# A change to a kernel

A Trainium2 kernel in raw Bass. Each change is traced through the code before it is run; then its result is given, and at the end why.

## The inputs

From the reference program:

~~~python
kernel_name = 'mk_lm_tower_d1_tok_ids1024_r4_2e9097'
~~~

The reference program's inputs, by name, type and shape:

~~~text
x: int32 [8, 512]
L0_tok_freqs: float32 [18]
L0_tok_W: float32 [256, 36]
L0_tok_b: float32 [256]
L0_tok_pad_embed: float32 [256]
L0_attn_w_qkv: float32 [768, 256]
L0_attn_w_out: float32 [256, 256]
L0_ffn_W_fc: float32 [1024, 256]
L0_ffn_ln_w: float32 [1024]
L0_ffn_ln_b: float32 [1024]
L0_ffn_W_proj: float32 [256, 1024]
~~~

## The kernel

This version passes the check below. Parts that the changes do not touch are left out, as marked.

~~~python
import concourse.bass as bass
from concourse import mybir
from contextlib import ExitStack
F32 = mybir.dt.float32
BF16 = mybir.dt.bfloat16
F16 = mybir.dt.float16
I32 = mybir.dt.int32
ALU = mybir.AluOpType
ACT = mybir.ActivationFunctionType
AX = mybir.AxisListType
P = 128
NSEQ, TILES = 8, 4
SEQ = TILES * P
D, HID = 256, 1024
HEADS, HD = 16, 16
GROUPS, GH = 4, 4
KD = D // P
HC = HID // P
NFREQ = 18
FEAT = 2 * NFREQ + 2
NT = NSEQ * TILES
TICKS = 11
SLOTS = 6
ROWS = SLOTS * HD
MROWS = 3
LOOP = (2, 5)
LN_EPS = 1e-5
EPS = 1e-6
TWO_PI = 6.283185307179586
MAGIC = 1.5 * 2.0 ** 23
NEG = -1.0e30
PI_A = round(TWO_PI * 2 ** 9) / 2 ** 9
PI_B = round((TWO_PI - PI_A) * 2 ** 27) / 2 ** 27
PI_C = TWO_PI - PI_A - PI_B
MAX_CHUNKS = [(0, 0, 4), (1, 0, 2), (1, 2, 2)] + [(2, h, 1) for h in range(GH)] + [(3, h, 1) for h in range(GH)]
SCORE_CHUNKS = [(0, h, 1) for h in range(GH)] + [(1, h, 1) for h in range(GH)] + [(2, 0, 2), (2, 2, 2), (3, 0, 4)]
LAST_CHUNK = [3, 7, 9, 10]
P_OFF = [0, 4 * SEQ, 4 * SEQ + 4 * 384, 4 * SEQ + 4 * 384 + 4 * 256]
P_LEN = 4 * (512 + 384 + 256 + 128)
ZT_TICK = {0: 0, 1: 1, 2: 2, 3: 3, 5: 4, 6: 5, 7: 6, 8: 7}
BANK_ORDER = ([(0, n) for n in ("down0", "attn", "attnT0", "attnT1", "proj0", "proj1")]
              + [(1, n) for n in ("down1", "attn", "gamma", "xT0", "xT1")]
              + [(2, n) for n in ("attn", "bias")]
              + [(3, n) for n in ("zT0", "zT1", "zT2", "zT3", "attn", "zT4", "zT5", "zT6", "zT7")])
def within(s, lo, hi):
    return lo <= s <= hi if isinstance(s, int) else lo < hi
def early(s):
    return isinstance(s, int) and s < 0
def at_most(n, most):
    return min(n, most) if isinstance(n, int) else n
def bank_present(s, g, name):
    if name in ("gamma", "bias"):
        return s == 0
    if name == "attn":
        return (1 <= s <= NSEQ) if g == 0 else (0 <= s < NSEQ)
    if name.startswith("down"):
        return 2 <= s <= NSEQ + 1
    return 1 <= s <= NSEQ
def bank_use(s, g, name):
    at = s if isinstance(s, int) else LOOP[0]
    n = sum(bank_present(x, gg, nm) for x in range(at) for gg, nm in BANK_ORDER)
    n += sum(bank_present(at, gg, nm) for gg, nm in BANK_ORDER[:BANK_ORDER.index((g, name))])
    if isinstance(s, int):
        return n
    each = sum(bank_present(LOOP[0], gg, nm) for gg, nm in BANK_ORDER)
    return s * each + (n - LOOP[0] * each)
def score_fill(s, g):
    if isinstance(s, int):
        return TICKS * min(max(4 * s + g, 0), NT) + 2 * TILES * min(max(s - 1 + (g > 2), 0), NSEQ)
    return (TICKS * 4 + 2 * TILES) * s + (TICKS * g + 2 * TILES * (-1 + (g > 2)))
def score_fill_at(s, g):
    return score_fill(s, g) + (2 * TILES if g == 2 and within(s, 1, NSEQ) else 0)
def layer_program(nc, x, freqs, tokw, tokb, tokpad, wqkv, wout, wfc, wproj, lnw, lnw_row, lnb,
                  rope_cos, rope_sin, ident_d, ident_d_b, tri_d, out):
    with ExitStack() as ctx:
        def sb(name, shape, dt):
            return ctx.enter_context(nc.sbuf_tensor(name, shape, dt))
        def pb(name):
            return ctx.enter_context(nc.psum_tensor(name, [P, 512], F32))
        def sem(name):
            return ctx.enter_context(nc.semaphore(name))
        feat_scr = nc.dram_tensor("feat_scr", [NSEQ, TILES, FEAT, P], F32, kind="Internal").ap()
        part_scr = nc.dram_tensor("part_scr", [NSEQ, 3, 4, P, SEQ], BF16, kind="Internal").ap()
        v_scr = nc.dram_tensor("v_scr", [NSEQ, P, TILES, HEADS, 2 * HD], F32, kind="Internal").ap()
        resid = sb("resid", [P, NSEQ, TILES, D], F32)
# ... lines 86 to 91 left out
        gelu = sb("gelu", [P, TILES, HID], F32)
        y_hi = sb("y_hi", [P, HC, SEQ], F16)
        y_lo = sb("y_lo", [P, HC, SEQ], F16)
        y_sb = sb("y_sb", [P, SEQ], F32)
        w_qkv = sb("w_qkv", [P, KD, 3 * D], F32)
        w_out = sb("w_out", [P, KD, D], F32)
        w_up = sb("w_up", [P, KD, HID], F16)
        w_down = sb("w_down", [P, HC, D], F16)
# ... lines 100 to 107 left out
        xn_t = sb("xn_t", [P, D], F32)
# ... lines 109 to 118 left out
        attn = sb("attn", [P, TILES, D], F32)
        attn_t = sb("attn_t", [P, KD, SEQ], F32)
# ... lines 121 to 123 left out
        out_sb = sb("out_sb", [P, 2, 2, D], F32)
# ... lines 125 to 131 left out
        lnw_c, lnb_c, lnw_s = sb("lnw_c", [P, HC], F32), sb("lnb_c", [P, HC], F32), sb("lnw_s", [P, HC], F32)
        w_max, w_rmax = sb("w_max", [P, 1], F32), sb("w_rmax", [P, 1], F32)
# ... lines 134 to 148 left out
        qk_bank = pb("qk_bank")
        out_bank = pb("out_bank")
        x_in, weights_in, w3_in = sem("x_in"), sem("weights_in"), sem("w3_in")
# ... lines 152 to 159 left out
        xnT_ps, xnT_sb, qk_ps, v_ps, v_kept = sem("xnT_ps"), sem("xnT_sb"), sem("qk_ps"), sem("v_ps"), sem("v_kept")
# ... lines 161 to 166 left out
        max_split, maxT_ps, maxT_sb = sem("max_split"), sem("maxT_ps"), sem("maxT_sb")
# ... lines 168 to 170 left out
        bank_full, bank_read = sem("bank_full"), sem("bank_read")
        ln2_hop, ln2_var, ln2_rstd, ln2_done = sem("ln2_hop"), sem("ln2_var"), sem("ln2_rstd"), sem("ln2_done")
        biased, x_hi_done = sem("biased"), sem("x_hi_done")
        ln3_hop, ln3_var, ln3_rstd, z_done = sem("ln3_hop"), sem("ln3_var"), sem("ln3_rstd"), sem("z_done")
        y_kept, y_hi_done, y_lo_done = sem("y_kept"), sem("y_hi_done"), sem("y_lo_done")
        stored = [sem("stored0"), sem("stored1")]
        def wait(eng, s, n):
            if not isinstance(n, int) or n > 0:
                eng.wait_ge(s, n)
        def apart(eng, passed):
            eng.sem_inc(passed, 1)
        def walk(eng, step):
            for s in range(-2, LOOP[0]):
                for g in range(4):
                    step(s, g)
            with eng.Fori(LOOP[0], LOOP[1]) as s:
                for g in range(4):
                    step(s, g)
            for s in range(LOOP[1], NSEQ + 2):
                for g in range(4):
                    step(s, g)
        def embed_bank(s, g):
            return pv_bank if early(s if g else s - 1) else qk_bank
        def ahead(s, g, lead):
            return (s, g + lead) if g + lead < 4 else (s + 1, g + lead - 4)
        block = ctx.enter_context(nc.Block())
        @block.sync
        def _(sp):
# ... lines 199 to 212 left out
            def step(s, g):
                T = 4 * s + g
# ... lines 215 to 244 left out
                    if within(q, 1, NSEQ):
                        sp.wait_ge(pv_done, 4 * T)
                    sp.dma_start(v_cur[:, r, :, :, :], v_scr[q, :, :, r * GH:(r + 1) * GH, :]).then_inc(v_in[r], 16)
                if g < 2 and within(s, 2, NSEQ + 1):
                    sp.wait_ge(bank_read, bank_use(s, g, f"down{g}") + 1)
                    sp.dma_start(out[s - 2, 2 * g:2 * g + 2].rearrange("t p d -> p t d"), out_sb[:, g, :, :]).then_inc(stored[g], 16)
            for i in range(2):
                sp.dma_start(feat_cur[0:FEAT, i, :], feat_scr[0, i]).then_inc(feat_in[i], 16)
            walk(sp, step)
# ... lines 254 to 256 left out
        def _(pool):
# ... lines 258 to 260 left out
            def pow_half(dst, src, var, rstd, n):
                pool.wait_ge(var, n)
                pool.tensor_tensor(dst, src, m_half[:, 0:dst.shape[1]], ALU.pow).then_inc(rstd, 1)
            def diagonal(s, g, kt, T):
                pool.wait_ge(score_read, score_fill_at(s, g) + LAST_CHUNK[kt] + 1)
                apart(pool, pool_passed)
                n = P * (TILES - kt)
                v = probs[:, P_OFF[kt]:P_OFF[kt] + GH * n].rearrange("p (h q) -> p h q", h=GH)[:, :, 0:P]
                pool.affine_select(out=v, in_=v, compare_op=ALU.is_ge, fill=0.0, base=0,
                                   pattern=[[0, GH], [1, P]], channel_multiplier=-1).then_inc(diag_done, 1)
            def step(s, g):
                T = 4 * s + g
# ... lines 273 to 283 left out
                    pow_half(rs1[:, :], ve1[:, :], ln1_var, ln1_rstd, n + 1)
                if score:
                    diagonal(s, g, 0, T)
                if tile:
                    pool.wait_ge(rope_terms, n)
                    wait(pool, qkT_ps, n - 1)
                    pool.tensor_tensor(roped[:, :], rope_a[:, :], rope_b[:, :], ALU.add).then_inc(rope_done, 1)
                if not early(s) and nxt:
                    pow_half(rs1[:, :], ve1[:, :], ln1_var, ln1_rstd, n + 1)
                if score:
                    diagonal(s, g, 1, T)
                if g == 1 and within(s, 1, NSEQ):
                    pool.wait_ge(ln2_done, 4 * s)
                    if isinstance(s, int) and s == 1:
                        pool.wait_ge(bank_read, bank_use(0, 2, "bias") + 1)
# ... lines 299 to 303 left out
                                       parts[1][:, :, g * P:(g + 1) * P], ALU.subtract).then_inc(part_c, 1)
                if score:
                    diagonal(s, g, 2, T)
            pow_half(rs1[:, :], ve1[:, :], ln1_var, ln1_rstd, 1)
            walk(pool, step)
        @block.scalar
        def _(act):
# ... lines 311 to 325 left out
            def exp_chunk(s, g, i, T):
                kt, h, nh = SCORE_CHUNKS[i]
                n = P * (TILES - kt)
                fill = score_fill_at(s, g) + i
                act.wait_ge(score_full, fill + 1)
                if i in (0, 4, 8, 10):
                    wait(act, pv_done, 4 * (T - 1) + kt + 1)
                a = P_OFF[kt] + h * n
                act.activation(probs[:, a:a + nh * n], score_bank[(g + i) % 2][:, 0:nh * n], ACT.Exp).then_inc(score_read, 1)
            def keep_residual(s, g, n):
                act.wait_ge(embedded, n)
                act.activation(resid[:, s + 2, g, :], embed_bank(s, g)[:, 0:D], ACT.Copy).then_inc(resid_kept, 1)
            def step(s, g):
                T = 4 * s + g
# ... lines 340 to 349 left out
                for t in range(TICKS):
# ... lines 351 to 357 left out
                        if within(mq if mr else mq - 1, 0, NSEQ):
                            act.wait_ge(rows_in[(mr - 1) % 4], 16 * ((mq if mr else mq - 1) + 1))
                        act.activation(max_rows[:, :], qk_bank[0:3 * GH * TILES, 0:P // 2].bitcast(BF16), ACT.Copy).then_inc(maxT_sb, 1)
                    if t == (2 if early(s) else 6) and nxt:
                        keep_residual(*ahead(s, g, 1), n + 1)
                    if t == 3 and within(s if g else s - 1, 0, NSEQ - 1):
                        act.wait_ge(pv_done, 4 * T)
                        act.activation(o_sb[:, :], pv_bank[:, :], ACT.Copy).then_inc(o_kept, 1)
                    if g == 0 and t in (6, 7) and outp:
                        act.wait_ge(bank_full, bank_use(s, g, f"attnT{t - 6}") + 1)
                        act.activation(attn_t[:, t - 6, :], out_bank[:, :], ACT.Copy).then_inc(bank_read, 1)
                    if g == 1 and t in (6, 8) and outp:
                        i = (t - 6) // 2
                        act.wait_ge(bank_full, bank_use(s, g, f"xT{i}") + 1)
                        act.activation(x_hi[:, 2 * i:2 * i + 2, :, :].rearrange("p a c n -> p (a c n)"), out_bank[:, :], ACT.Copy).then_inc(x_hi_done, 1)
                    if t == 5 and tile:
                        act.wait_ge(v_ps, n)
                        if g == 0:
                            wait(act, parts_out, 64 * (s + 2))
                        act.activation(v_stage[:, g, :, 0:HD], tile_bank[:, 0:D].rearrange("p (h e) -> p h e", e=HD), ACT.Copy).then_inc(v_kept, 1)
                    if g == 3 and t in ZT_TICK and outp:
                        c = ZT_TICK[t]
                        act.wait_ge(bank_full, bank_use(s, g, f"zT{c}") + 1)
                        wait(act, y_lo_done, HC * (s - 1) + c)
                        act.activation(y_sb[:, :], out_bank[:, :], ACT.Copy, scale=lnw_s[:, c:c + 1]).then_inc(bank_read, 1)
                    if t == 7 and tile:
                        act.wait_ge(qkT_ps, n)
                        act.activation(parts[0][:, :, g * P:(g + 1) * P], tile_bank[:, :].rearrange("p (c t) -> p c t", c=4), ACT.Copy).then_inc(part_a, 1)
            keep_residual(-2, 0, 1)
            walk(act, step)
        @block.vector
        def _(dve):
            def hop(sm, n, instruction):
                instruction.then_inc(sm, 1)
                dve.wait_ge(sm, n)
            def maximum_chunk(s, g, i, T):
                block_, h, nh = MAX_CHUNKS[i]
                n = P * (block_ + 1)
                use = TICKS * (T + 2) + i
                dve.wait_ge(max_full, use + 1)
                dve.tensor_reduce(out=neg_max[:, h:h + nh, block_], in_=max_bank[(g + i) % 2][:, 0:nh * n].rearrange("p (h k) -> p h k", h=nh),
                                  axis=AX.X, op=ALU.max, negate=True).then_inc(max_read, 1)
            def norm1_variance(s, g, n):
                dve.wait_ge(resid_kept, n)
                k = 2 * (n - 1)
                apart(dve, dve_passed)
                hop(ln1_hop, k + 1, dve.bn_stats(st1[:, :], resid[:, s + 2, g, :]))
                apart(dve, dve_passed)
                hop(ln1_hop, k + 2, dve.bn_aggr(mv1[:, :], st1[:, :]))
                dve.tensor_scalar(ve1[:, :], mv1[:, 1:2], LN_EPS, None, ALU.add).then_inc(ln1_var, 1)
            def norm1(s, g, n):
                dve.wait_ge(ln1_rstd, n)
                wait(dve, xnT_ps, n - 1)
                dve.tensor_scalar(xn[:, :], resid[:, s + 2, g, :], mv1[:, 0:1], rs1[:, :], ALU.subtract, ALU.mult).then_inc(ln1_done, 1)
            def step(s, g):
                T = 4 * s + g
# ... lines 414 to 444 left out
                    hop(bank_read, bank_use(0, 2, "bias") + 1, dve.tensor_copy(bias_row[:, :], out_bank[:, 0:D]))
                for t in range(TICKS):
                    if maxi and start + t < TICKS:
                        maximum_chunk(s, g, start + t, T)
                    if t == (2 if early(s) else 7) and nxt:
                        norm1_variance(*ahead(s, g, 1), n + 1)
                    if g == 0 and t == 0 and within(s, 2, NSEQ + 1) or g == 1 and t == 1 and within(s, 2, NSEQ + 1):
                        dve.wait_ge(bank_full, bank_use(s, g, f"down{g}") + 1)
                        dve.wait_ge(biased, s - 1)
                        if within(s, 3, NSEQ + 2):
                            dve.wait_ge(stored[g], 16 * (s - 2))
                        dve.scalar_tensor_tensor(out_sb[:, g, :, :], out_bank[:, :].rearrange("p (t d) -> p t d", t=2), w_max[:, :],
                                                 resid[:, s - 2, 2 * g:2 * g + 2, :], ALU.mult, ALU.add).then_inc(bank_read, 1)
                    if t == (5 if early(s) else 9) and nxt:
                        norm1(*ahead(s, g, 1), n + 1)
                    if t == 8 and tile:
                        dve.wait_ge(part_a, n)
                        wait(dve, part_c, n - 1)
                        hop(rest_done, n, dve.tensor_tensor(rest[:, :].rearrange("p (c t) -> p c t", c=4), tile_bank[:, :].rearrange("p (c t) -> p c t", c=4),
                                                            parts[0][:, :, g * P:(g + 1) * P], ALU.subtract))
                        dve.tensor_copy(parts[1][:, :, g * P:(g + 1) * P], rest[:, :].rearrange("p (c t) -> p c t", c=4)).then_inc(part_b, 1)
                    if t == 5 and within(s if g else s - 1, 0, NSEQ - 1):
                        pg = (g - 1) % 4
                        dve.wait_ge(bank_full, bank_use(s, g, "attn") + 1)
                        if g == 1:
                            wait(dve, bank_full, bank_use(s, 0, "attnT1") + 1 if not isinstance(s, int) or s >= 1 else 0)
                        o = out_bank[:, :].rearrange("p (t h e) -> p t h e", t=TILES, h=GH)
                        hop(den_hop, T, dve.reciprocal(r_den[:, :, :], o[:, :, :, HD]))
                        dve.tensor_tensor(attn[:, :, pg * 64:pg * 64 + 64].rearrange("p t (h e) -> p t h e", h=GH), o[:, :, :, 0:HD],
                                          r_den[:, :, :].unsqueeze(3).broadcast_to([P, TILES, GH, HD]), ALU.mult).then_inc(bank_read, 1)
                    if t in (0, 9) and within(s if t else s, 1, NSEQ) and (g == 0 and t == 9 or g == 1 and t == 0):
                        i = 0 if t else 1
                        dve.wait_ge(bank_full, bank_use(s, 0, f"proj{i}") + 1)
                        r2 = resid[:, s - 1, 2 * i:2 * i + 2, :]
                        dve.tensor_tensor(r2, out_bank[:, :].rearrange("p (t d) -> p t d", t=2), r2, ALU.add).then_inc(bank_read, 1)
                    if g == 1 and t == 1 and outp:
                        dve.wait_ge(bank_read, bank_use(s, 0, "proj1") + 1)
                        apart(dve, dve_passed)
                        for u in range(TILES):
                            dve.bn_stats(st2[:, u, :], resid[:, s - 1, u, :]).then_inc(ln2_hop, 1)
# ... lines 485 to 487 left out
                            dve.bn_aggr(mv2[:, u, :], st2[:, u, :]).then_inc(ln2_hop, 1)
                        dve.wait_ge(ln2_hop, 8 * s)
                        dve.tensor_scalar(ve2[:, :], mv2[:, :, 1], LN_EPS, None, ALU.add).then_inc(ln2_var, 1)
                    if g == 1 and t == 4 and outp:
                        dve.wait_ge(ln2_rstd, s)
                        for u in range(TILES):
                            dve.tensor_scalar(xn2[:, u, :], resid[:, s - 1, u, :], mv2[:, u, 0:1], rs2[:, u:u + 1], ALU.subtract, ALU.mult).then_inc(ln2_done, 1)
                    if g == 1 and t in (6, 8) and outp:
                        i = (t - 6) // 2
                        dve.wait_ge(x_hi_done, 2 * (s - 1) + i + 1)
                        dve.tensor_tensor(x_lo[:, 2 * i:2 * i + 2, :, :].rearrange("p a c n -> p (a c n)"), out_bank[:, :],
                                          x_hi[:, 2 * i:2 * i + 2, :, :].rearrange("p a c n -> p (a c n)"), ALU.subtract).then_inc(bank_read, 1)
                    if t == 4 and tile:
                        dve.wait_ge(qk_ps, n)
                        wait(dve, rope_done, n - 1)
                        if isinstance(n, int) and n == 1:
# ... lines 504 to 511 left out
                        u = t - 1
                        dve.wait_ge(ln3_rstd, s)
                        dve.tensor_scalar(gelu[:, u, :], gelu[:, u, :], mv3[:, u, 0:1], rs3[:, u:u + 1], ALU.subtract, ALU.mult).then_inc(z_done, 1)
                    if g == 3 and t in ZT_TICK and outp:
                        c = ZT_TICK[t]
                        k = bank_use(s, g, f"zT{c}") + 1
                        dve.wait_ge(bank_read, k)
                        hop(y_hi_done, HC * (s - 1) + c + 1, dve.tensor_copy(y_hi[:, c, :], y_sb[:, :]))
                        dve.tensor_tensor(y_lo[:, c, :], y_sb[:, :], y_hi[:, c, :], ALU.subtract).then_inc(y_lo_done, 1)
                if isinstance(s, int) and s == 0:
                    constants(g)
            def constants(g):
                if g == 0:
                    wf, wp = wfc_f.rearrange("p c n -> p (c n)"), wproj_f.rearrange("p c n -> p (c n)")
                    dve.tensor_reduce(out=abs_sum[:, 0:1], in_=wf, axis=AX.X, op=ALU.add, apply_absolute_value=True)
                    dve.tensor_reduce(out=abs_sum[:, 1:2], in_=wp, axis=AX.X, op=ALU.add, apply_absolute_value=True).then_inc(abs_done, 1)
                    hop(const_hop, 2, dve.tensor_reduce(out=w_max[:, :], in_=lnw_bc, axis=AX.X, op=ALU.max, apply_absolute_value=True))
                    hop(const_hop, 3, dve.tensor_scalar(w_max[:, :], w_max[:, :], 1e-30, None, ALU.max))
                    hop(const_hop, 4, dve.reciprocal(w_rmax[:, :], w_max[:, :]))
                    dve.tensor_scalar(lnw_s[:, :], lnw_c[:, :], w_rmax[:, :], None, ALU.mult)
                    dve.tensor_copy(lnb_wide, lnb_c[:, :].unsqueeze(2).broadcast_to([P, HC, P])).then_inc(down_ready, 1)
                if g == 1:
                    dve.wait_ge(bank_full, bank_use(0, 1, "gamma") + 1)
                    n_w = float(D * HID)
                    hop(const_hop, 5, dve.tensor_scalar(tau[:, :], out_bank[:, 0:2], 0.5 / n_w, 0.5 * EPS, ALU.mult, ALU.add))
                    hop(bank_read, bank_use(0, 1, "gamma") + 1, dve.tensor_scalar(ntau[:, :], out_bank[:, 0:2], -0.5 / n_w, -0.5 * EPS, ALU.mult, ALU.add))
                if g in (1, 2):
                    i = g - 1
                    w = (wfc_f, wproj_f)[i].rearrange("p c n -> p (c n)")
                    hop(const_hop, 6 + 2 * i, dve.tensor_scalar(below, w, ntau[:, i:i + 1], None, ALU.is_lt))
                    hop(const_hop, 7 + 2 * i, dve.scalar_tensor_tensor(w, w, tau[:, i:i + 1], below, ALU.is_gt, ALU.subtract))
                    dve.tensor_copy((w_up, w_down)[i][:, :, :].rearrange("p c n -> p (c n)"), w).then_inc(down_ready, 1)
            def angles():
                k = [0]
                def th(instruction):
                    k[0] += 1
                    hop(trig_hop, k[0], instruction)
# ... lines 549 to 583 left out
        def _(pe):
# ... lines 585 to 591 left out
            def bank(s, g, name):
                use = bank_use(s, g, name)
                wait(pe, bank_read, use)
                return use
            def maximum_chunk(s, g, i, T):
                block_, h, nh = MAX_CHUNKS[i]
                q, r = ahead(s, g, 2)
                n = P * (block_ + 1)
                use = TICKS * (T + 2) + i
                if i == 0:
                    pe.wait_ge(packs_in[r], 96 * (q + 1))
                    pe.wait_ge(thresholds, 2)
                wait(pe, max_read, use - 1)
                dst = max_bank[(g + i) % 2]
                for j in range(nh):
                    o = (h + j) * SEQ
                    pe.matmul(dst[:, j * n:(j + 1) * n], q_pack[0:ROWS, r, o + block_ * P:o + (block_ + 1) * P],
                              k_pack[0:ROWS, r, o:o + n], start=True, stop=False)
                    last = pe.matmul(dst[:, (j + 1) * n - P:(j + 1) * n], ident_b[:, :], tri[:, :], start=False, stop=True)
                last.then_inc(max_full, 1)
            def score_chunk(s, g, i, T):
                kt, h, nh = SCORE_CHUNKS[i]
                n = P * (TILES - kt)
                if i == 0:
                    pe.wait_ge(rows_in[g], 16 * (s + 1))
                wait(pe, score_read, score_fill_at(s, g) + i - 1)
                dst = score_bank[(g + i) % 2]
                for j in range(nh):
                    o = (h + j) * SEQ + kt * P
                    last = pe.matmul(dst[:, j * n:(j + 1) * n], k_pack[:, g, o:o + P], q_pack[:, g, o:o + n], start=True, stop=True)
                last.then_inc(score_full, 1)
            def values(s, g, kt, T):
                pe.wait_ge(diag_done, 4 * T + kt + 1)
                if kt == 0:
                    pe.wait_ge(v_in[g], 16 * (s + 1))
                    wait(pe, o_kept, T)
                n = P * (TILES - kt)
                for h in range(GH):
                    last = pe.matmul(pv_bank[32 * h:32 * h + 32, kt * P:SEQ], v_cur[:, g, kt, h, :],
                                     probs[:, P_OFF[kt] + h * n:P_OFF[kt] + (h + 1) * n], start=(kt == 0), stop=(kt == 3))
                last.then_inc(pv_done, 1)
# ... lines 633 to 642 left out
                        last = pe.matmul(score_bank[b % 2][:, :], x_part[:, u, c, :], w_up[:, c, half * 512:half * 512 + 512], start=(k == 0), stop=(k == 3))
                        k += 1
                last.then_inc(score_full, 1)
            def down_pair(s, g):
                use = bank(s, g, f"down{g}")
                pe.wait_ge(y_lo_done, HC * (s - 1))
                for j in range(2):
                    u = 2 * g + j
                    k = 0
                    for c in range(HC):
                        for y_part in (y_hi, y_lo):
                            last = pe.matmul(out_bank[:, j * D:(j + 1) * D], y_part[:, c, u * P:(u + 1) * P], w_down[:, c, :], start=(k == 0), stop=(k == 2 * HC - 1))
                            k += 1
                last.then_inc(bank_full, 1)
            def embed(s, g, n):
                pe.wait_ge(feat_in[g], 16 * (s + 3))
                if embed_bank(s, g) is qk_bank:
                    pe.wait_ge(rope_terms, n - 1)
                else:
                    wait(pe, resid_kept, n - 1)
                pe.matmul(embed_bank(s, g)[:, 0:D], feat_cur[:, g % 2, :], w_tok[:, :], start=True, stop=True).then_inc(embedded, 1)
            def step(s, g):
                T = 4 * s + g
# ... lines 666 to 680 left out
                for t in range(TICKS):
# ... lines 682 to 686 left out
                        values(ps_, pg, 2, T - 1)
                    if t == 2 and before:
                        values(ps_, pg, 3, T - 1)
                    if g == 0 and t == 0 and within(s, 2, NSEQ + 1) or g == 1 and t == 1 and within(s, 2, NSEQ + 1):
                        down_pair(s, g)
                    if t == 1 and tile:
                        pe.wait_ge(ln1_done, n)
                        wait(pe, rope_terms, n - 1)
# ... lines 695 to 703 left out
                        pe.transpose(qk_bank[0:3 * GH * TILES, 0:P // 2].bitcast(BF16), max_parts[:, :, :, :].rearrange("p a h t -> p (a h t)"), ident_b[:, :]).then_inc(maxT_ps, 1)
                    if t == (1 if early(s) else 6) and nxt:
                        embed(*ahead(s, g, 1), n + 1)
                    if t == 4 and before:
                        pe.wait_ge(o_kept, T)
                        bank(s, g, "attn")
                        for u in range(TILES):
                            last = pe.transpose(out_bank[:, u * P:(u + 1) * P], o_sb[:, u * P:(u + 1) * P], ident[:, :])
                        last.then_inc(bank_full, 1)
                    if t == 3 and tile:
                        pe.wait_ge(xnT_sb, n)
                        if isinstance(n, int) and n == 1:
                            pe.wait_ge(weights_in, 16 * 9)
                        if within(mq, 0, NSEQ - 1):
                            pe.wait_ge(maxT_sb, T + 2)
                        for c in range(KD):
                            last = pe.matmul(qk_bank[:, :], xn_t[:, c * P:(c + 1) * P], w_qkv[:, c, 0:2 * D], start=(c == 0), stop=(c == KD - 1))
                        last.then_inc(qk_ps, 1)
                    if t == 4 and tile:
                        wait(pe, rest_done, n - 1)
                        for c in range(KD):
                            last = pe.matmul(tile_bank[:, 0:D], xn_t[:, c * P:(c + 1) * P], w_qkv[:, c, 2 * D:3 * D], start=(c == 0), stop=(c == KD - 1))
                        last.then_inc(v_ps, 1)
                    if t == 6 and score:
                        values(s, g, 0, T)
                    if t == 10 and score:
                        values(s, g, 1, T)
                    if g == 0 and t in (6, 7) and outp:
                        c = t - 6
                        bank(s, g, f"attnT{c}")
                        for u in range(TILES):
                            last = pe.transpose(out_bank[:, u * P:(u + 1) * P], attn[:, u, c * P:(c + 1) * P], ident[:, :])
                        last.then_inc(bank_full, 1)
                    if g == 0 and t in (8, 10) and outp:
                        i = (t - 8) // 2
                        bank(s, g, f"proj{i}")
                        for j in range(2):
                            u = 2 * i + j
                            for c in range(KD):
                                last = pe.matmul(out_bank[:, j * D:(j + 1) * D], attn_t[:, c, u * P:(u + 1) * P], w_out[:, c, :], start=(c == 0), stop=(c == KD - 1))
                        last.then_inc(bank_full, 1)
                    if g == 1 and t in (6, 8) and outp:
                        i = (t - 6) // 2
                        if i == 0:
                            pe.wait_ge(ln2_done, 4 * s)
                        bank(s, g, f"xT{i}")
                        for j in range(2):
                            for c in range(KD):
                                last = pe.transpose(out_bank[:, (2 * j + c) * P:(2 * j + c + 1) * P], xn2[:, 2 * i + j, c * P:(c + 1) * P], ident[:, :])
                        last.then_inc(bank_full, 1)
                    if g == 3 and t in ZT_TICK and outp:
                        c = ZT_TICK[t]
                        if c == 0:
                            pe.wait_ge(z_done, 4 * s)
                        bank(s, g, f"zT{c}")
                        for u in range(TILES):
                            last = pe.transpose(out_bank[:, u * P:(u + 1) * P], gelu[:, u, c * P:(c + 1) * P], ident[:, :])
                        last.then_inc(bank_full, 1)
                    if t == 7 and tile:
                        pe.wait_ge(rope_done, n)
                        pe.wait_ge(v_kept, n)
                        for c in range(4):
# ... lines 766 to 780 left out
INPUTS = ["x", "freqs", "tokw", "tokb", "tokpad", "wqkv", "wout", "wfc", "wproj", "lnw", "lnw_row", "lnb",
          "rope_cos", "rope_sin", "ident", "ident_b", "tri"]
def kernel(x, L0_tok_freqs, L0_tok_W, L0_tok_b, L0_tok_pad_embed, L0_attn_w_qkv, L0_attn_w_out,
# ... lines 784 to 791 left out
    w_qkv = f(L0_attn_w_qkv)
# ... lines 793 to 798 left out
    def table(a, b):
        one = np.repeat(np.concatenate([a, b], axis=1), GH, axis=1)
        both = np.stack([one / np.float32(HD ** 0.5), one], axis=1)
        return lay(both.reshape(TILES, P, 2, 64).transpose(1, 0, 2, 3))
# ... lines 803 to 810 left out
    args = [nc.dram_tensor(f"in_{k}", arrays[k].shape, mybir.dt.from_np(arrays[k].dtype), kind="ExternalInput").ap() for k in INPUTS]
    out = nc.dram_tensor("out", (NSEQ, TILES, P, D), F32, kind="ExternalOutput").ap()
# ... lines 813 to 816 left out
~~~

## The check

Each version is built for the chip and then run in the instruction-level simulator with its race detector on. The run must end, and the outputs must be finite and agree with the reference within bounds. A version can fail by a data race, a semaphore race, a deadlock, NaN or inf, wrong values, a read of memory that it has not written, or a refusal by the build. The simulator fills memory that was never written with NaN and refuses most reads of bytes that still belong to an earlier tile.

## Change 1, to the kernel above

~~~diff
--- before.py
+++ after.py
@@ -37,11 +37,11 @@
 LAST_CHUNK = [3, 7, 9, 10]
 P_OFF = [0, 4 * SEQ, 4 * SEQ + 4 * 384, 4 * SEQ + 4 * 384 + 4 * 256]
 P_LEN = 4 * (512 + 384 + 256 + 128)
-ZT_TICK = {0: 0, 1: 1, 2: 2, 3: 3, 5: 4, 6: 5, 7: 6, 8: 7}
-BANK_ORDER = ([(0, n) for n in ("down0", "attn", "attnT0", "attnT1", "proj0", "proj1")]
-              + [(1, n) for n in ("down1", "attn", "gamma", "xT0", "xT1")]
-              + [(2, n) for n in ("attn", "bias")]
-              + [(3, n) for n in ("zT0", "zT1", "zT2", "zT3", "attn", "zT4", "zT5", "zT6", "zT7")])
+ZT_CHUNK = {(2, 7): 0, (2, 9): 1, (3, 0): 2, (3, 2): 3, (3, 3): 4, (3, 7): 5, (3, 8): 6, (3, 9): 7}
+BANK_ORDER = ([(0, n) for n in ("down0", "attn", "attnT0", "attnT1", "proj0")]
+              + [(1, n) for n in ("proj1", "attn", "gamma", "xT0", "xT1")]
+              + [(2, n) for n in ("down1", "attn", "bias", "zT0", "zT1")]
+              + [(3, n) for n in ("zT2", "zT3", "zT4", "attn", "zT5", "zT6", "zT7")])
 def within(s, lo, hi):
     return lo <= s <= hi if isinstance(s, int) else lo < hi
 def early(s):
@@ -92,7 +92,7 @@
         gelu = sb("gelu", [P, TILES, HID], F32)
         y_hi = sb("y_hi", [P, HC, SEQ], F16)
         y_lo = sb("y_lo", [P, HC, SEQ], F16)
-        y_sb = sb("y_sb", [P, SEQ], F32)
+        y_sb = sb("y_sb", [P, 2, SEQ], F32)
         w_qkv = sb("w_qkv", [P, KD, 3 * D], F32)
         w_out = sb("w_out", [P, KD, D], F32)
         w_up = sb("w_up", [P, KD, HID], F16)
@@ -172,7 +172,7 @@
         ln2_hop, ln2_var, ln2_rstd, ln2_done = sem("ln2_hop"), sem("ln2_var"), sem("ln2_rstd"), sem("ln2_done")
         biased, x_hi_done = sem("biased"), sem("x_hi_done")
         ln3_hop, ln3_var, ln3_rstd, z_done = sem("ln3_hop"), sem("ln3_var"), sem("ln3_rstd"), sem("z_done")
-        y_kept, y_hi_done, y_lo_done = sem("y_kept"), sem("y_hi_done"), sem("y_lo_done")
+        y_hi_done, y_lo_even, y_lo_odd = sem("y_hi_done"), sem("y_lo_even"), sem("y_lo_odd")
         stored = [sem("stored0"), sem("stored1")]
         def wait(eng, s, n):
             if not isinstance(n, int) or n > 0:
@@ -245,9 +245,10 @@
                     if within(q, 1, NSEQ):
                         sp.wait_ge(pv_done, 4 * T)
                     sp.dma_start(v_cur[:, r, :, :, :], v_scr[q, :, :, r * GH:(r + 1) * GH, :]).then_inc(v_in[r], 16)
-                if g < 2 and within(s, 2, NSEQ + 1):
-                    sp.wait_ge(bank_read, bank_use(s, g, f"down{g}") + 1)
-                    sp.dma_start(out[s - 2, 2 * g:2 * g + 2].rearrange("t p d -> p t d"), out_sb[:, g, :, :]).then_inc(stored[g], 16)
+                if g % 2 == 0 and within(s, 2, NSEQ + 1):
+                    i = g // 2
+                    sp.wait_ge(bank_read, bank_use(s, g, f"down{i}") + 1)
+                    sp.dma_start(out[s - 2, 2 * i:2 * i + 2].rearrange("t p d -> p t d"), out_sb[:, i, :, :]).then_inc(stored[i], 16)
             for i in range(2):
                 sp.dma_start(feat_cur[0:FEAT, i, :], feat_scr[0, i]).then_inc(feat_in[i], 16)
             walk(sp, step)
@@ -261,6 +262,10 @@
             def pow_half(dst, src, var, rstd, n):
                 pool.wait_ge(var, n)
                 pool.tensor_tensor(dst, src, m_half[:, 0:dst.shape[1]], ALU.pow).then_inc(rstd, 1)
+            def low_part(s, c):
+                if within(s, 1, NSEQ):
+                    pool.wait_ge(y_hi_done, HC * (s - 1) + c + 1)
+                    pool.tensor_tensor(y_lo[:, c, :], y_sb[:, 1, :], y_hi[:, c, :], ALU.subtract).then_inc(y_lo_odd, 1)
             def diagonal(s, g, kt, T):
                 pool.wait_ge(score_read, score_fill_at(s, g) + LAST_CHUNK[kt] + 1)
                 apart(pool, pool_passed)
@@ -284,6 +289,8 @@
                     pow_half(rs1[:, :], ve1[:, :], ln1_var, ln1_rstd, n + 1)
                 if score:
                     diagonal(s, g, 0, T)
+                if g == 3:
+                    low_part(s, 3)
                 if tile:
                     pool.wait_ge(rope_terms, n)
                     wait(pool, qkT_ps, n - 1)
@@ -304,6 +311,11 @@
                                        parts[1][:, :, g * P:(g + 1) * P], ALU.subtract).then_inc(part_c, 1)
                 if score:
                     diagonal(s, g, 2, T)
+                if g == 2:
+                    low_part(s, 1)
+                if g == 3:
+                    low_part(s, 5)
+                    low_part(s, 7)
             pow_half(rs1[:, :], ve1[:, :], ln1_var, ln1_rstd, 1)
             walk(pool, step)
         @block.scalar
@@ -358,29 +370,29 @@
                         if within(mq if mr else mq - 1, 0, NSEQ):
                             act.wait_ge(rows_in[(mr - 1) % 4], 16 * ((mq if mr else mq - 1) + 1))
                         act.activation(max_rows[:, :], qk_bank[0:3 * GH * TILES, 0:P // 2].bitcast(BF16), ACT.Copy).then_inc(maxT_sb, 1)
-                    if t == (2 if early(s) else 6) and nxt:
+                    if t == (2 if early(s) else 7) and nxt:
                         keep_residual(*ahead(s, g, 1), n + 1)
                     if t == 3 and within(s if g else s - 1, 0, NSEQ - 1):
                         act.wait_ge(pv_done, 4 * T)
                         act.activation(o_sb[:, :], pv_bank[:, :], ACT.Copy).then_inc(o_kept, 1)
-                    if g == 0 and t in (6, 7) and outp:
-                        act.wait_ge(bank_full, bank_use(s, g, f"attnT{t - 6}") + 1)
-                        act.activation(attn_t[:, t - 6, :], out_bank[:, :], ACT.Copy).then_inc(bank_read, 1)
-                    if g == 1 and t in (6, 8) and outp:
-                        i = (t - 6) // 2
+                    if g == 0 and t in (8, 9) and outp:
+                        act.wait_ge(bank_full, bank_use(s, g, f"attnT{t - 8}") + 1)
+                        act.activation(attn_t[:, t - 8, :], out_bank[:, :], ACT.Copy).then_inc(bank_read, 1)
+                    if g == 1 and t in (8, 10) and outp:
+                        i = (t - 8) // 2
                         act.wait_ge(bank_full, bank_use(s, g, f"xT{i}") + 1)
                         act.activation(x_hi[:, 2 * i:2 * i + 2, :, :].rearrange("p a c n -> p (a c n)"), out_bank[:, :], ACT.Copy).then_inc(x_hi_done, 1)
-                    if t == 5 and tile:
+                    if t == 6 and tile:
                         act.wait_ge(v_ps, n)
                         if g == 0:
                             wait(act, parts_out, 64 * (s + 2))
                         act.activation(v_stage[:, g, :, 0:HD], tile_bank[:, 0:D].rearrange("p (h e) -> p h e", e=HD), ACT.Copy).then_inc(v_kept, 1)
-                    if g == 3 and t in ZT_TICK and outp:
-                        c = ZT_TICK[t]
+                    if (g, t) in ZT_CHUNK and outp:
+                        c = ZT_CHUNK[g, t]
                         act.wait_ge(bank_full, bank_use(s, g, f"zT{c}") + 1)
-                        wait(act, y_lo_done, HC * (s - 1) + c)
-                        act.activation(y_sb[:, :], out_bank[:, :], ACT.Copy, scale=lnw_s[:, c:c + 1]).then_inc(bank_read, 1)
-                    if t == 7 and tile:
+                        wait(act, y_lo_odd if c % 2 else y_lo_even, HC // 2 * (s - 1) + c // 2)
+                        act.activation(y_sb[:, c % 2, :], out_bank[:, :], ACT.Copy, scale=lnw_s[:, c:c + 1]).then_inc(bank_read, 1)
+                    if t == 9 and tile:
                         act.wait_ge(qkT_ps, n)
                         act.activation(parts[0][:, :, g * P:(g + 1) * P], tile_bank[:, :].rearrange("p (c t) -> p c t", c=4), ACT.Copy).then_inc(part_a, 1)
             keep_residual(-2, 0, 1)
@@ -446,39 +458,38 @@
                 for t in range(TICKS):
                     if maxi and start + t < TICKS:
                         maximum_chunk(s, g, start + t, T)
-                    if t == (2 if early(s) else 7) and nxt:
+                    if t == (2 if early(s) else 8) and nxt:
                         norm1_variance(*ahead(s, g, 1), n + 1)
-                    if g == 0 and t == 0 and within(s, 2, NSEQ + 1) or g == 1 and t == 1 and within(s, 2, NSEQ + 1):
-                        dve.wait_ge(bank_full, bank_use(s, g, f"down{g}") + 1)
+                    if g % 2 == 0 and t == 4 and within(s, 2, NSEQ + 1):
+                        i = g // 2
+                        dve.wait_ge(bank_full, bank_use(s, g, f"down{i}") + 1)
                         dve.wait_ge(biased, s - 1)
                         if within(s, 3, NSEQ + 2):
-                            dve.wait_ge(stored[g], 16 * (s - 2))
-                        dve.scalar_tensor_tensor(out_sb[:, g, :, :], out_bank[:, :].rearrange("p (t d) -> p t d", t=2), w_max[:, :],
-                                                 resid[:, s - 2, 2 * g:2 * g + 2, :], ALU.mult, ALU.add).then_inc(bank_read, 1)
-                    if t == (5 if early(s) else 9) and nxt:
+                            dve.wait_ge(stored[i], 16 * (s - 2))
+                        dve.scalar_tensor_tensor(out_sb[:, i, :, :], out_bank[:, :].rearrange("p (t d) -> p t d", t=2), w_max[:, :],
+                                                 resid[:, s - 2, 2 * i:2 * i + 2, :], ALU.mult, ALU.add).then_inc(bank_read, 1)
+                    if t == (6 if early(s) else 10) and nxt:
                         norm1(*ahead(s, g, 1), n + 1)
-                    if t == 8 and tile:
+                    if t == 10 and tile:
                         dve.wait_ge(part_a, n)
                         wait(dve, part_c, n - 1)
                         hop(rest_done, n, dve.tensor_tensor(rest[:, :].rearrange("p (c t) -> p c t", c=4), tile_bank[:, :].rearrange("p (c t) -> p c t", c=4),
                                                             parts[0][:, :, g * P:(g + 1) * P], ALU.subtract))
                         dve.tensor_copy(parts[1][:, :, g * P:(g + 1) * P], rest[:, :].rearrange("p (c t) -> p c t", c=4)).then_inc(part_b, 1)
-                    if t == 5 and within(s if g else s - 1, 0, NSEQ - 1):
+                    if t == 6 and within(s if g else s - 1, 0, NSEQ - 1):
                         pg = (g - 1) % 4
                         dve.wait_ge(bank_full, bank_use(s, g, "attn") + 1)
-                        if g == 1:
-                            wait(dve, bank_full, bank_use(s, 0, "attnT1") + 1 if not isinstance(s, int) or s >= 1 else 0)
                         o = out_bank[:, :].rearrange("p (t h e) -> p t h e", t=TILES, h=GH)
                         hop(den_hop, T, dve.reciprocal(r_den[:, :, :], o[:, :, :, HD]))
                         dve.tensor_tensor(attn[:, :, pg * 64:pg * 64 + 64].rearrange("p t (h e) -> p t h e", h=GH), o[:, :, :, 0:HD],
                                           r_den[:, :, :].unsqueeze(3).broadcast_to([P, TILES, GH, HD]), ALU.mult).then_inc(bank_read, 1)
-                    if t in (0, 9) and within(s if t else s, 1, NSEQ) and (g == 0 and t == 9 or g == 1 and t == 0):
-                        i = 0 if t else 1
-                        dve.wait_ge(bank_full, bank_use(s, 0, f"proj{i}") + 1)
+                    if g == 1 and t in (0, 2) and outp:
+                        i = t // 2
+                        dve.wait_ge(bank_full, bank_use(s, i, f"proj{i}") + 1)
                         r2 = resid[:, s - 1, 2 * i:2 * i + 2, :]
                         dve.tensor_tensor(r2, out_bank[:, :].rearrange("p (t d) -> p t d", t=2), r2, ALU.add).then_inc(bank_read, 1)
-                    if g == 1 and t == 1 and outp:
-                        dve.wait_ge(bank_read, bank_use(s, 0, "proj1") + 1)
+                    if g == 1 and t == 2 and outp:
+                        dve.wait_ge(bank_read, bank_use(s, 1, "proj1") + 1)
                         apart(dve, dve_passed)
                         for u in range(TILES):
                             dve.bn_stats(st2[:, u, :], resid[:, s - 1, u, :]).then_inc(ln2_hop, 1)
@@ -488,16 +499,16 @@
                             dve.bn_aggr(mv2[:, u, :], st2[:, u, :]).then_inc(ln2_hop, 1)
                         dve.wait_ge(ln2_hop, 8 * s)
                         dve.tensor_scalar(ve2[:, :], mv2[:, :, 1], LN_EPS, None, ALU.add).then_inc(ln2_var, 1)
-                    if g == 1 and t == 4 and outp:
+                    if g == 1 and t == 5 and outp:
                         dve.wait_ge(ln2_rstd, s)
                         for u in range(TILES):
                             dve.tensor_scalar(xn2[:, u, :], resid[:, s - 1, u, :], mv2[:, u, 0:1], rs2[:, u:u + 1], ALU.subtract, ALU.mult).then_inc(ln2_done, 1)
-                    if g == 1 and t in (6, 8) and outp:
-                        i = (t - 6) // 2
+                    if g == 1 and t in (8, 10) and outp:
+                        i = (t - 8) // 2
                         dve.wait_ge(x_hi_done, 2 * (s - 1) + i + 1)
                         dve.tensor_tensor(x_lo[:, 2 * i:2 * i + 2, :, :].rearrange("p a c n -> p (a c n)"), out_bank[:, :],
                                           x_hi[:, 2 * i:2 * i + 2, :, :].rearrange("p a c n -> p (a c n)"), ALU.subtract).then_inc(bank_read, 1)
-                    if t == 4 and tile:
+                    if t == 5 and tile:
                         dve.wait_ge(qk_ps, n)
                         wait(dve, rope_done, n - 1)
                         if isinstance(n, int) and n == 1:
@@ -512,12 +523,13 @@
                         u = t - 1
                         dve.wait_ge(ln3_rstd, s)
                         dve.tensor_scalar(gelu[:, u, :], gelu[:, u, :], mv3[:, u, 0:1], rs3[:, u:u + 1], ALU.subtract, ALU.mult).then_inc(z_done, 1)
-                    if g == 3 and t in ZT_TICK and outp:
-                        c = ZT_TICK[t]
-                        k = bank_use(s, g, f"zT{c}") + 1
-                        dve.wait_ge(bank_read, k)
-                        hop(y_hi_done, HC * (s - 1) + c + 1, dve.tensor_copy(y_hi[:, c, :], y_sb[:, :]))
-                        dve.tensor_tensor(y_lo[:, c, :], y_sb[:, :], y_hi[:, c, :], ALU.subtract).then_inc(y_lo_done, 1)
+                    if (g, t - 1) in ZT_CHUNK and outp:
+                        c = ZT_CHUNK[g, t - 1]
+                        dve.wait_ge(bank_read, bank_use(s, g, f"zT{c}") + 1)
+                        dve.tensor_copy(y_hi[:, c, :], y_sb[:, c % 2, :]).then_inc(y_hi_done, 1)
+                        if c % 2 == 0:
+                            dve.wait_ge(y_hi_done, HC * (s - 1) + c + 1)
+                            dve.tensor_tensor(y_lo[:, c, :], y_sb[:, 0, :], y_hi[:, c, :], ALU.subtract).then_inc(y_lo_even, 1)
                 if isinstance(s, int) and s == 0:
                     constants(g)
             def constants(g):
@@ -643,17 +655,18 @@
                         last = pe.matmul(score_bank[b % 2][:, :], x_part[:, u, c, :], w_up[:, c, half * 512:half * 512 + 512], start=(k == 0), stop=(k == 3))
                         k += 1
                 last.then_inc(score_full, 1)
-            def down_pair(s, g):
-                use = bank(s, g, f"down{g}")
-                pe.wait_ge(y_lo_done, HC * (s - 1))
-                for j in range(2):
-                    u = 2 * g + j
-                    k = 0
-                    for c in range(HC):
-                        for y_part in (y_hi, y_lo):
-                            last = pe.matmul(out_bank[:, j * D:(j + 1) * D], y_part[:, c, u * P:(u + 1) * P], w_down[:, c, :], start=(k == 0), stop=(k == 2 * HC - 1))
-                            k += 1
-                last.then_inc(bank_full, 1)
+            def down_piece(s, g, t):
+                i, u = g // 2, g + t // 2
+                if t == 0:
+                    bank(s, g, f"down{i}")
+                for c in range(t % 2 * HC // 2, (t % 2 + 1) * HC // 2):
+                    if g == 0 and t < 2:
+                        pe.wait_ge(y_lo_odd if c % 2 else y_lo_even, HC // 2 * (s - 2) + c // 2 + 1)
+                    for k, y_part in enumerate((y_hi, y_lo)):
+                        last = pe.matmul(out_bank[:, t // 2 * D:(t // 2 + 1) * D], y_part[:, c, u * P:(u + 1) * P], w_down[:, c, :],
+                                         start=(c + k == 0), stop=(c + k == HC))
+                if t == 3:
+                    last.then_inc(bank_full, 1)
             def embed(s, g, n):
                 pe.wait_ge(feat_in[g], 16 * (s + 3))
                 if embed_bank(s, g) is qk_bank:
@@ -687,8 +700,8 @@
                         values(ps_, pg, 2, T - 1)
                     if t == 2 and before:
                         values(ps_, pg, 3, T - 1)
-                    if g == 0 and t == 0 and within(s, 2, NSEQ + 1) or g == 1 and t == 1 and within(s, 2, NSEQ + 1):
-                        down_pair(s, g)
+                    if g % 2 == 0 and t < 4 and within(s, 2, NSEQ + 1):
+                        down_piece(s, g, t)
                     if t == 1 and tile:
                         pe.wait_ge(ln1_done, n)
                         wait(pe, rope_terms, n - 1)
@@ -704,22 +717,24 @@
                         pe.transpose(qk_bank[0:3 * GH * TILES, 0:P // 2].bitcast(BF16), max_parts[:, :, :, :].rearrange("p a h t -> p (a h t)"), ident_b[:, :]).then_inc(maxT_ps, 1)
                     if t == (1 if early(s) else 6) and nxt:
                         embed(*ahead(s, g, 1), n + 1)
-                    if t == 4 and before:
+                    if t == 5 and before:
                         pe.wait_ge(o_kept, T)
                         bank(s, g, "attn")
                         for u in range(TILES):
                             last = pe.transpose(out_bank[:, u * P:(u + 1) * P], o_sb[:, u * P:(u + 1) * P], ident[:, :])
                         last.then_inc(bank_full, 1)
-                    if t == 3 and tile:
-                        pe.wait_ge(xnT_sb, n)
-                        if isinstance(n, int) and n == 1:
-                            pe.wait_ge(weights_in, 16 * 9)
-                        if within(mq, 0, NSEQ - 1):
-                            pe.wait_ge(maxT_sb, T + 2)
-                        for c in range(KD):
-                            last = pe.matmul(qk_bank[:, :], xn_t[:, c * P:(c + 1) * P], w_qkv[:, c, 0:2 * D], start=(c == 0), stop=(c == KD - 1))
-                        last.then_inc(qk_ps, 1)
-                    if t == 4 and tile:
+                    if t in (3, 4) and tile:
+                        c = t - 3
+                        if c == 0:
+                            pe.wait_ge(xnT_sb, n)
+                            if isinstance(n, int) and n == 1:
+                                pe.wait_ge(weights_in, 16 * 9)
+                            if within(mq, 0, NSEQ - 1):
+                                pe.wait_ge(maxT_sb, T + 2)
+                        last = pe.matmul(qk_bank[:, :], xn_t[:, c * P:(c + 1) * P], w_qkv[:, c, 0:2 * D], start=(c == 0), stop=(c == KD - 1))
+                        if c == 1:
+                            last.then_inc(qk_ps, 1)
+                    if t == 5 and tile:
                         wait(pe, rest_done, n - 1)
                         for c in range(KD):
                             last = pe.matmul(tile_bank[:, 0:D], xn_t[:, c * P:(c + 1) * P], w_qkv[:, c, 2 * D:3 * D], start=(c == 0), stop=(c == KD - 1))
@@ -728,22 +743,22 @@
                         values(s, g, 0, T)
                     if t == 10 and score:
                         values(s, g, 1, T)
-                    if g == 0 and t in (6, 7) and outp:
-                        c = t - 6
+                    if g == 0 and t in (7, 8) and outp:
+                        c = t - 7
                         bank(s, g, f"attnT{c}")
                         for u in range(TILES):
                             last = pe.transpose(out_bank[:, u * P:(u + 1) * P], attn[:, u, c * P:(c + 1) * P], ident[:, :])
                         last.then_inc(bank_full, 1)
-                    if g == 0 and t in (8, 10) and outp:
-                        i = (t - 8) // 2
+                    if (g, t) in ((0, 10), (1, 1)) and outp:
+                        i = g
                         bank(s, g, f"proj{i}")
                         for j in range(2):
                             u = 2 * i + j
                             for c in range(KD):
                                 last = pe.matmul(out_bank[:, j * D:(j + 1) * D], attn_t[:, c, u * P:(u + 1) * P], w_out[:, c, :], start=(c == 0), stop=(c == KD - 1))
                         last.then_inc(bank_full, 1)
-                    if g == 1 and t in (6, 8) and outp:
-                        i = (t - 6) // 2
+                    if g == 1 and t in (7, 9) and outp:
+                        i = (t - 7) // 2
                         if i == 0:
                             pe.wait_ge(ln2_done, 4 * s)
                         bank(s, g, f"xT{i}")
@@ -751,15 +766,15 @@
                             for c in range(KD):
                                 last = pe.transpose(out_bank[:, (2 * j + c) * P:(2 * j + c + 1) * P], xn2[:, 2 * i + j, c * P:(c + 1) * P], ident[:, :])
                         last.then_inc(bank_full, 1)
-                    if g == 3 and t in ZT_TICK and outp:
-                        c = ZT_TICK[t]
+                    if (g, t) in ZT_CHUNK and outp:
+                        c = ZT_CHUNK[g, t]
                         if c == 0:
                             pe.wait_ge(z_done, 4 * s)
                         bank(s, g, f"zT{c}")
                         for u in range(TILES):
                             last = pe.transpose(out_bank[:, u * P:(u + 1) * P], gelu[:, u, c * P:(c + 1) * P], ident[:, :])
                         last.then_inc(bank_full, 1)
-                    if t == 7 and tile:
+                    if t == 8 and tile:
                         pe.wait_ge(rope_done, n)
                         pe.wait_ge(v_kept, n)
                         for c in range(4):
~~~

### Trace

1. The diff in order.
   - `ZT_TICK` becomes `ZT_CHUNK[(g, t)]`. `BANK_ORDER` moves proj1 to g=1, down1 to g=2, and zT0, zT1 to g=2 (`out_bank`, `bank_full`, `bank_read`).
   - `y_sb` becomes [P, 2, SEQ] F32, 2 KiB more per partition.
   - `y_lo_done` splits into `y_lo_even` and `y_lo_odd`; the unused `y_kept` goes.
   - SP: the output store moves to g 0 and 2, with index `i`.
   - Pool: new `low_part` writes `y_lo` for odd chunks, after diagonal 0 (c=3), at the end of g=2 (c=1) and at the end of g=3 (c=5, 7).
   - ACT: later ticks for residual, attnT, xT, V, part_a; zT goes by parity.
   - DVE: later ticks; the down read moves to t=4; proj reads move to g=1 t=0, 2; one `attnT1` wait is removed; zT lags one tick.
   - PE: `down_piece`, split QK matmuls, later transposes.

2. Bank numbering. In a steady s the order is down0, attn, attnT0, attnT1, proj0 | proj1, attn, xT0, xT1 | down1, attn, zT0, zT1 | zT2, zT3, zT4, attn, zT5, zT6, zT7. PE ticks are g=0: 0-3, 5, 7, 8, 10; g=1: 1, 5, 7, 9; g=2: 0-3, 5, 7, 9; g=3: 0, 2, 3, 5, 7, 8, 9. They match the list. The count per s is unchanged, and gamma and bias occur only at s=0, where neither down nor zT is present. This closes on `bank(s, g, ...)`, which waits for every earlier use to be read.

3. `down_piece` flags. t=0 does c 0..3 and t=1 does c 4..7, for the first column half; t=2, 3 do the second. `c + k == 0` holds only for c=0, k=0. `c + k == HC` holds only for c=7, k=1. The second half's start clears bits over the bank, but the first half is complete by then, and the Trainium skill's PSUM page says only bits are cleared, not data. u = g + t//2 gives 0, 1 and 2, 3. Each wait `HC // 2 * (s - 2) + c // 2 + 1` at s=2 asks for 1..4 of each parity, which s=1 supplies. Closed.

4. Are `y_hi`/`y_lo` overwritten while down1 at (s, 2) still reads them? The DVE write of `y_hi[:, 0]` waits for `bank_read` of zT0, ACT waits for `bank_full` of zT0, and PE issues zT0 after down1. The skill's tensor page has matmuls start and complete in program order. Pool's `y_lo` write waits for `y_hi_done`, later still. Closed.

5. `y_sb` reuse. Even c waits for `y_lo_even` at 4(s-1)+c/2, and odd c for `y_lo_odd` at 4(s-1)+c//2: the previous chunk of that parity. Pool's subtract waits for the DVE copy first, so both readers are covered. Each semaphore has one producer. Operands of `low_part` are all SBUF, so the ban on GpSimd in PSUM is not met. Memory safety closes; the cost is that ACT now waits on Pool.

6. Removed wait on `attnT1` in DVE at g=1. DVE now waits for `bank_full` of attn at (s, 1), which PE produces after attnT1, proj0 and proj1. `attn` has been read by then. Closed.

7. proj1 and LN2. DVE reads proj0 at g=1 t=0 and proj1 at t=2, PE issues proj1 at t=1 after proj0 is read, and LN2 waits for `bank_use(s, 1, "proj1") + 1`. Closed. The LN3 and up lines are left out (step, up_chunk), so zT0 at (2, 7) against `z_done` rests partly on unseen code. The old PE wait at (3, 0), with DVE's own zT0 wait at (3, 0), puts the DVE normalisation `u = t - 1` before g=3, presumably at g=2 t=1..4, ahead of t=7.

8. Can ACT's new wait on Pool form a cycle? Take s=1, g=3, a step with both `tile` (sequence s+2=3) and `outp`. Before it, ACT has:
   - c=1 at (2, 9): needs `y_lo_odd` ≥ 0, none.
   - c=3 at (3, 2): needs ≥ 1, from `low_part(s, 1)` at the end of Pool's g=2. Pool gets there after part_c of g=2, fed by ACT's part_a at (2, 9). ACT has passed that. Fine.
   - c=5 at (3, 7): needs ≥ 2, from `low_part(s, 3)` directly after diagonal 0 of g=3. That needs early exp chunks and `y_hi_done` for c=3, set by DVE at (3, 3). Fine.

9. Next, c=7 at (3, 9): `wait(act, y_lo_odd if c % 2 else y_lo_even, HC // 2 * (s - 1) + c // 2)` asks for `y_lo_odd` ≥ 3. The third increment is `low_part(s, 5)`. Pool issues it under the second `if g == 3:`, after `diagonal(s, g, 2, T)`, and that follows the instruction on `parts[1][:, :, g * P:(g + 1) * P]` which increments `part_c`.

10. What does that part_c instruction wait for? The wait is in left-out lines, but its operand is the current g's slice of `parts[1]`, written this step by DVE's `tensor_copy(...).then_inc(part_b, 1)`. A race-free kernel must wait for that copy, n=16 for sequence 3, tile 3. The copy now sits at DVE `t == 10 and tile`, behind `dve.wait_ge(part_a, n)`.

11. Who raises `part_a` to 16? ACT, in `if t == 9 and tile:`, printed after the `(g, t) in ZT_CHUNK` block in the same tick. ACT's stream is in order, so the zT7 activation with its wait on `y_lo_odd` ≥ 3 comes first. The loop is:
   - ACT zT7 waits for `y_lo_odd` 3.
   - Pool `low_part(1, 5)` sits behind part_c 16.
   - part_c 16 waits for DVE's part_b 16.
   - DVE waits for `part_a` 16.
   - `part_a` 16 sits behind ACT zT7.

   No other engine increments `y_lo_odd` or `part_a`. The old code had DVE make every `y_lo`, and part_a sat at t=7, so ACT did not depend on Pool here.

12. Could diagonal 2 alone already block? It needs chunk 9's exp, whose tick is left out; if it is t=9 ahead of zT, it passes. That does not rescue part_c, which comes earlier on Pool.

13. Weighing. The bank order, flags, buffer reuse and removed wait all close. The cycle in steps 9 to 11 is met at s=1, g=3 on every schedule, before any output is stored. Its one unseen link is Pool's wait for the DVE copy, which the operand forces. The forecast is a deadlock.

Verdict before the run: it deadlocks (chance of passing: 6 in 100).

### Result

The version deadlocked.

~~~text
DeadlockException: Deadlock detected!
simulate(): machine quiescent with 8 timeline(s) still parked — deadlock:
  Core 0: DVE waits for ACT, ACT waits for PL, PL waits for DVE.
  The program has branches, so an instruction said to be still to come may never run.
  Core 0: DVE is stuck at I-3603 (EventSemaphore, just before kernel.py:476): part_a (Sem138) is 15 and must be >= 16. ACT I-1721 (Activation, kernel.py:397) would add 1, but comes 1 instruction after I-1719, where ACT is stuck; 8 more instructions would add to it.
  Core 0: ACT is stuck at I-1719 (Activation, kernel.py:394): y_lo_odd (Sem182) is 2 and must be >= 3. PL I-877 (TensorTensor, kernel.py:268) would add 1, but comes 3 instructions after I-872, where PL is stuck; 21 more instructions would add to it.
  Core 0: PL is stuck at I-872 (TensorTensor, kernel.py:310): part_b (Sem140) is 15 and must be >= 16. DVE I-3606 (TensorCopy, kernel.py:478) would add 1, but comes 2 instructions after I-3603, where DVE is stuck; 8 more instructions would add to it.
  Core 0: PE is stuck at I-9723 (FusedRegOps, just before kernel.py:666): bank_read (Sem169) is 22 and must be >= 23. ACT I-1719 (Activation, kernel.py:394) would add 1, but ACT is stuck at it; 99 more instructions would add to it.
  Core 0: SP is stuck at I-9645 (FusedRegOps, just before kernel.py:222): part_c (Sem141) is 15 and must be >= 16. PL I-872 (TensorTensor, kernel.py:310) would add 1, but PL is stuck at it; 8 more instructions would add to it.
~~~

## Trying a fix

Steps 9 to 11 found this loop: ACT holds at `y_lo_odd` 2 of 3, Pool at `part_b` 15 of 16, DVE at `part_a` 15 of 16. Issuing `low_part(s, 5)` before Pool's `part_c` instruction cuts it; moving ACT's `part_a` would leave diagonal 2 in between.

~~~diff
--- before.py
+++ after.py
@@ -300,4 +300,6 @@
                 if score:
                     diagonal(s, g, 1, T)
+                if g == 3:
+                    low_part(s, 5)
                 if g == 1 and within(s, 1, NSEQ):
                     pool.wait_ge(ln2_done, 4 * s)
@@ -315,5 +317,4 @@
                     low_part(s, 1)
                 if g == 3:
-                    low_part(s, 5)
                     low_part(s, 7)
             pow_half(rs1[:, :], ve1[:, :], ln1_var, ln1_rstd, 1)
~~~

Chunk 5 needs the `y_hi` copy at DVE (3, 8), which follows ACT's zT5 at (3, 7) and needs neither `part_a` 16 nor zT7. Pool can therefore raise `y_lo_odd` to 3 before `part_c`. The odd chunks keep their order and counts, and no memory is added. The main risk is a second fault from s=2 onward, where the down pieces and output stores first run; left-out waits could also matter. A pass is likely. Chance of passing: 83 in 100.

The patched version passed the check.

The run confirms that the cycle is gone and that the later steps, with the down pieces and output stores, pass the check; the patched version was not run on a chip. The patch cures the fault and keeps Pool's share of the low parts. It gives up some freedom: at g=3 Pool's `part_c` work and `diagonal(s, g, 2, T)` now follow `low_part(s, 5)`. `low_part(s, 7)` can stay last, since its waiters come in the following s.

## Why change 1 failed

An in-order engine never reaches an increment printed behind a wait that depends on that increment. The rule comes from the code's instruction streams. Before the change, the `y_lo` increments on which ACT waited came from DVE alone, and none stood behind a later `part_a`. The Trainium skill's page on debugging hangs lists unsatisfiable semaphore waits as a cause, so a chip would hang too (not run).

The trace in hindsight. The forecast of a deadlock was right, and steps 9 to 11 decided it. Step 10 inferred Pool's wait for `part_b` from the operand, since that line is left out; the message confirms it. Step 7 guessed the normalisation tick ("presumably at g=2 t=1..4"); the failing run shows that zT0 to zT6 at s=1 were not blocked, and the patched version ran to the end. Step 12 left the tick of exp chunk 9 open; the failing run did not test it, because Pool stopped before `diagonal(s, g, 2, T)`, and in the patched version chunk 5 no longer depends on it.

To carry over. When part of a chain moves to another in-order engine, write out for each new wait what stands before its increment on the producer, and check that none of it needs something the waiting engine issues later, even later in the same tick.
